# A change to a kernel

A Trainium2 kernel in Tile for eight cores. Each change is traced through the code before it is run; then its result is given, and at the end why.

## The inputs

From the reference program:

~~~python
kernel_name = 'mk_cond_resid_d2_seqx_r2_6e4bb0'
_drawn_inputs = setup_float32
def setup_float32(seed: int=0):
    np.random.seed(seed)
    _w = jnp.asarray
    def _rec_inputs():
        import jax
        import jax.numpy as jnp
        _rk = jax.random.key(0)
        x = -1.528e-05 + 0.9999 * jax.random.normal(jax.random.fold_in(_rk, 1), (128, 128, 512), jnp.float32)
        _lenS = 128 - jax.random.randint(jax.random.fold_in(_rk, 7), (128,), 0, max(1, 128 // 4) + 1, jnp.int32)
        _lenS2 = 128 - jax.random.randint(jax.random.fold_in(_rk, 8), (128,), 0, max(1, 128 // 4) + 1, jnp.int32)
        cond_1024 = -0.00608245 + 1.00131 * jax.random.normal(jax.random.fold_in(_rk, 11), (128, 512), jnp.float32)
        return (x, cond_1024)
    x, cond_1024 = _rec_inputs()
    def _L0_cond_setup():
        import jax, jax.numpy as jnp
        import numpy as np
        LATENT = 512
        key = jax.random.key(0)
        k1, k2, k3, k4 = jax.random.split(key, 4)
        B, T, D = (64, 256, LATENT)
        h_t = jax.random.normal(k1, (B, D), dtype=jnp.float32)
        z = jax.random.normal(k2, (B, T, D), dtype=jnp.float32)
        bound = 1.0 / np.sqrt(2 * D)
        W = jax.random.uniform(k3, (D, 2 * D), minval=-bound, maxval=bound, dtype=jnp.float32)
        b = jax.random.uniform(k4, (D,), minval=-bound, maxval=bound, dtype=jnp.float32)
        alpha = jnp.full((D,), 0.1, dtype=jnp.float32)
        return {'h_t': h_t, 'z': z, 'W': W, 'b': b, 'alpha': alpha}
    _L0_cond_all = _L0_cond_setup()
    _L0_cond_in = {k: v for k, v in _L0_cond_all.items() if k in ('W', 'b', 'alpha')}
    del _L0_cond_all
    def _L1_cond_setup():
        import jax, jax.numpy as jnp
        import numpy as np
        N, T, D, H = (64, 256, 512, 512)
        key = jax.random.key(0)
        k1, k2, k3, k4 = jax.random.split(key, 4)
        x = jax.random.normal(k1, (N, T, D), dtype=jnp.float32)
        h0 = jax.random.normal(k2, (N, H), dtype=jnp.float32)
        Wx = jax.random.normal(k3, (D, H), dtype=jnp.float32) / jnp.sqrt(jnp.float32(D))
        Wh = jax.random.normal(k4, (H, H), dtype=jnp.float32) / jnp.sqrt(jnp.float32(H))
        b = jnp.zeros((H,), dtype=jnp.float32)
        return {'x': x, 'h0': h0, 'Wx': Wx, 'Wh': Wh, 'b': b}
    _L1_cond_all = _L1_cond_setup()
    _L1_cond_in = {k: v for k, v in _L1_cond_all.items() if k in ('Wx', 'Wh', 'b')}
    del _L1_cond_all
    return {'x': x, 'cond_1024': cond_1024, 'L0_cond_W': _L0_cond_in['W'], 'L0_cond_b': _L0_cond_in['b'], 'L0_cond_alpha': _L0_cond_in['alpha'], 'L1_cond_Wx': _L1_cond_in['Wx'], 'L1_cond_Wh': _L1_cond_in['Wh'], 'L1_cond_b': _L1_cond_in['b']}
def setup_float32(seed=0):
    import zlib
    import numpy as np
    out = dict(_drawn_inputs(seed))
    spreads = {'L0_cond_alpha': (0.10000000149011612, 0.6), 'L1_cond_b': (0.0, 0.1)}
    factors = {'L0_cond_b': 26.719}
    for name, (base, spread) in spreads.items():
        noise = np.random.default_rng([zlib.crc32(name.encode()), seed]).standard_normal(out[name].shape)
        drawn = base * np.exp(spread * noise) if base else spread * noise
        out[name] = jnp.asarray(drawn.astype(out[name].dtype))
    for name, factor in factors.items():
        out[name] = (out[name] * factor).astype(out[name].dtype)
    return out
def setup_inputs():
    return {k: jnp.asarray(v).astype(jnp.bfloat16) for k, v in setup_float32(0).items()}
~~~

## The kernel

This version passes the check below.

~~~python
from concourse import bass, mybir
F32 = mybir.dt.float32
BF = mybir.dt.bfloat16
ACTF = mybir.ActivationFunctionType
ALU = mybir.AluOpType
ENG = mybir.EngineType
T = 128
NB = 16
D = 512
B = 16
LAG = 5
def input_shard_spec():
    return {
        "x": (("core_a", "core_b", "hbm"), None, None),
        "cond_1024": (("core_a", "core_b", "hbm"), None),
    }
def kernel(tc, ins, outs):
    nc = tc.nc
    out = outs[0]
    x = ins["x"]
    pe, act, dve, pool, sp = nc.tensor, nc.scalar, nc.vector, nc.gpsimd, nc.sync
    pid = nc.sync.partition_id()
    is0 = pid == 0
    from contextlib import ExitStack
    es = ExitStack()
    with es:
        cst = es.enter_context(tc.tile_pool(name="cst", bufs=1))
        recvp = es.enter_context(tc.tile_pool(name="recvp", bufs=1))
        ring = es.enter_context(tc.tile_pool(name="ring", bufs=1))
        psum = es.enter_context(tc.tile_pool(name="psum", bufs=1, space=bass.MemoryType.PSUM))
        ident = cst.tile([128, 128], BF, name="ident")
        wT = cst.tile([128, 8, 512], BF, name="wT")
        wx = cst.tile([128, 4, 512], BF, name="wx")
        wh = cst.tile([128, 4, 512], BF, name="wh")
        wnat = [cst.tile([128, 1024], BF, name=f"wnat{o}") for o in range(4)]
        zeros = cst.tile([128, 512], BF, name="zeros")
        condn = cst.tile([16, 512], BF, name="condn")
        small = cst.tile([12, 128], BF, name="small")
        cols = cst.tile([128, 12], F32, name="cols")
        leak = cst.tile([128, 4, 16], F32, name="leak")
        b1rep = cst.tile([128, 2, 4, 16], BF, name="b1rep")
        b0rep = cst.tile([128, 4, 8, 16], BF, name="b0rep")
        warm = cst.tile([128, 8], F32, name="warm")
        hinit = cst.tile([128, 4, 16], BF, name="hinit")
        GRP = ((0, 1), (1, 3), (3, 4))
        sg = [cst.tile([128, 16 * (b - a), 2], F32, name=f"sg{a}") for a, b in GRP]
        recv = [recvp.tile([128, 8, 512], BF, name=f"recv{j}") for j in range(NB)]
        def ptile(shape, dt, tag, bufs=1):
            return psum.tile(shape, dt, name=tag, tag=tag, bufs=bufs)
        def rtile(shape, dt, tag, bufs):
            return ring.tile(shape, dt, name=tag, tag=tag, bufs=bufs)
        u1 = ptile([128, 4, 8, 1, 16], F32, "u1")
        u2 = [ptile([128, 8, 2, 16], F32, f"u2{r}") for r in range(2)]
        u3 = ptile([128, 4, 8, 1, 16], F32, "u3")
        wbank = [ptile([128, 2, 4, 4, 16], F32, f"w{r}") for r in range(2)]
        def u_blk(g, j):
            if g == 1:
                return u2[j % 2]
            return (u1, u2, u3)[g][:, j % 4]
        def u_m(m, j):
            g, mm = ((0, 0), (1, 0), (1, 1), (2, 0))[m]
            return u_blk(g, j)[:, :, mm, :]
        xs_t = {}
        def load_x(j, eng=None):
            t = rtile([128, 512], BF, "xs", 4)
            (eng or sp).dma_start(out=t[:], in_=x[:, 8 * j:8 * j + 8, :].rearrange("b t d -> t b d"))
            xs_t[j] = t
        wf_t, w_t, xT_t, ZL_t, H0_t, X1_t, H1_t, YT_t, Y_t = ({} for _ in range(9))
        tt = ptile([128, 2, 4, 128], BF, "tt")
        def in_transpose(j, c):
            if c == 0:
                xT_t[j] = rtile([128, 4, 8, 16], BF, "xT", 4)
            pe.transpose(tt[:, 0, c, :], xs_t[j][:, 128 * c:128 * c + 128], ident[:])
        def in_evac(j, c, n=1):
            dve.tensor_copy(xT_t[j][:, c:c + n].rearrange("p c t b -> p c (t b)"), tt[:, 0, c:c + n, :])
        def zfill(j, c):
            if c == 0:
                ZL_t[j] = rtile([128, 8, 4, 16, 2], F32, "ZL", 3)
            pool.tensor_copy(ZL_t[j][:, :, c, :, 0], xT_t[j][:, c, :, :])
        def ubias(j, m, eng=None):
            (dve.tensor_copy if eng is None else eng.copy)(u_m(m, j), b0rep[:, m])
        def proj0(j, m, k):
            pe.matmul(u_m(m, j), wT[:, 4 + k, 128 * m:128 * m + 128], xT_t[j][:, k],
                      start=False, stop=False, skip_group_check=True)
        def wbias(q, h):
            if h == 0 and q not in w_t:
                wf_t[q] = wf_t[q % 2]
                w_t[q] = wf_t[q][:, 0]
            s = slice(2 * h, 2 * h + 2)
            dve.tensor_copy(w_t[q][:, s], b1rep[:])
        def proj1(q, m, k):
            j, h = divmod(q, 2)
            pe.matmul(w_t[q][:, :, m, :], wx[:, k, 128 * m:128 * m + 128],
                      X1_t[j][:, k, 4 * h:4 * h + 4, :],
                      start=False, stop=False, skip_group_check=True)
        def h0_prev(t, k):
            if t == 0:
                return hinit[:, k, :]
            j, i = divmod(t - 1, 8)
            return H0_t[j][:, k, i, :]
        def h1_prev(t, k):
            if t == 0:
                return hinit[:, k, :]
            j, i = divmod(t - 1, 8)
            return H1_t[j][:, k, i, :]
        def hl(t):
            j, i = divmod(t, 8)
            src = hinit[:] if t == 0 else H0_t[(t - 1) // 8][:, :, (t - 1) % 8, :]
            dve.tensor_tensor(ZL_t[j][:, i, :, :, 1], src, leak[:], ALU.mult)
        def mm0(t, k, m):
            j, i = divmod(t, 8)
            pe.matmul(u_m(m, j)[:, i, :], wT[:, k, 128 * m:128 * m + 128], h0_prev(t, k),
                      start=False, stop=False, skip_group_check=True)
        PH1 = [(0, 0), (0, 1), (0, 2), (0, 3)]
        PH2 = [(1, 0), (2, 0), (1, 1), (2, 1)]
        PH3 = [(3, 0), (3, 1), (1, 2), (2, 2), (3, 2), (1, 3), (2, 3), (3, 3)]
        v3 = None
        def l0_sig(t):
            j, i = divmod(t, 8)
            for g, (a, b) in enumerate(GRP):
                act.activation(sg[g][:, :, 1], u_blk(g, j)[:, i].rearrange("p c b -> p (c b)"), ACTF.Sigmoid)
        def l0_scan(t, vt):
            j, i = divmod(t, 8)
            for g, (a, b) in enumerate(GRP):
                dve.tensor_tensor_scan(vt[g][:].rearrange("p n w -> p (n w)"),
                                       sg[g][:].rearrange("p n w -> p (n w)"),
                                       ZL_t[j][:, i, a:b].rearrange("p c b w -> p (c b w)"),
                                       0.0, ALU.mult, ALU.add)
        def l0_tanh(t, vt):
            j, i = divmod(t, 8)
            if i == 0:
                H0_t[j] = rtile([128, 4, 8, 16], BF, "H0", 3)
            for g, (a, b) in enumerate(GRP):
                act.activation(H0_t[j][:, a:b, i, :], vt[g][:, :, 1].rearrange("p (c b) -> p c b", c=b - a), ACTF.Tanh)
        def x1add(a, b):
            j, i = divmod(a, 8)
            if i == 0:
                X1_t[j] = rtile([128, 4, 8, 16], BF, "X1", 4)
            s = slice(i, i + b - a)
            pool.tensor_tensor(X1_t[j][:, :, s, :], xT_t[j][:, :, s, :], H0_t[j][:, :, s, :], ALU.add)
        def mm1(t, m, k):
            q, i = divmod(t, 4)
            pe.matmul(w_t[q][:, i, m, :], wh[:, k, 128 * m:128 * m + 128], h1_prev(t, k),
                      start=False, stop=False, skip_group_check=True)
        def l1_act(t):
            q, i = divmod(t, 4)
            j, i8 = divmod(t, 8)
            if i8 == 0:
                H1_t[j] = rtile([128, 4, 8, 16], BF, "H1", 3)
            act.activation(H1_t[j][:, :, i8, :], w_t[q][:, i, :, :], ACTF.Tanh)
        def ysum(a, b):
            j, i = divmod(a, 8)
            if i == 0:
                YT_t[j] = rtile([128, 4, 8, 16], BF, "YT", 3)
            s = slice(i, i + b - a)
            pool.tensor_tensor(YT_t[j][:, :, s, :], X1_t[j][:, :, s, :], H1_t[j][:, :, s, :], ALU.add)
        def out_pe(j, c):
            if c == 0:
                Y_t[j] = rtile([128, 512], BF, "Y", 3)
            pe.transpose(tt[:, 1, c, :], YT_t[j][:, c].rearrange("p t b -> p (t b)"), ident[:])
        def out_evac(j, c):
            dve.tensor_copy(Y_t[j][:, 128 * c:128 * c + 128], tt[:, 1, c, :])
        cc = es.enter_context(tc.collective(replica_groups=[list(range(8))], shared_outs=[r[:] for r in recv], sems=NB))
        def send(j):
            inc = cc.remote_dma_broadcast_einops(recv[j][:], Y_t[j][:], remote_sem=cc.sems[j], repeat="R p f -> S p R f")
            cc.wait_inc(cc.sems[j], inc, acquire=[recv[j][:]])
        def store(j):
            for r in range(8):
                sp.dma_start(out=out[16 * r:16 * r + 16, 8 * j:8 * j + 8, :].rearrange("b t d -> t b d"),
                             in_=recv[j][:, r, :], cond=is0)
        def zero_bank(tile, n=1, w=512):
            for _ in range(n):
                pe.matmul(tile, zeros[:, 0:128], zeros[:, 0:w], start=True, stop=False, skip_group_check=True)
        W = ins["L0_cond_W"]
        with tc.manual_schedule(engines={ENG.PE, ENG.Activation, ENG.DVE, ENG.Pool}):
            sp.dma_start(out=wnat[0][:], in_=W[0:128, :])
            act.dma_start(out=wnat[1][:], in_=W[128:256, :])
            load_x(0)
            act.dma_start(out=wnat[2][:], in_=W[256:384, :])
            sp.dma_start(out=small[0:4, :], in_=ins["L0_cond_b"][:].rearrange("(c p) -> c p", c=4))
            act.dma_start(out=condn[:], in_=ins["cond_1024"][:, :])
            sp.dma_start(out=wnat[3][:], in_=W[384:512, :])
            dve.memset(zeros[:], 0.0)
            dve.memset(ident[:], 1.0)
            pool.affine_select(out=ident[:], in_=ident[:], pattern=[[-1, 128]], compare_op=ALU.is_equal,
                               fill=0.0, base=0, channel_multiplier=1)
            act.activation(warm[:], zeros[:, 0:8], ACTF.Sigmoid)
            sp.dma_start(out=small[4:8, :], in_=ins["L0_cond_alpha"][:].rearrange("(c p) -> c p", c=4))
            sp.dma_start(out=small[8:12, :], in_=ins["L1_cond_b"][:].rearrange("(c p) -> c p", c=4))
            load_x(1)
            sp.dma_start(out=wx[:], in_=ins["L1_cond_Wx"][:, :].rearrange("(k p) o -> p k o", p=128))
            load_x(2)
            sp.dma_start(out=wh[:], in_=ins["L1_cond_Wh"][:, :].rearrange("(k p) o -> p k o", p=128))
            for g in range(3):
                dve.memset(sg[g][:], 0.0)
            for u in (u1, u3):
                zero_bank(u[:].rearrange("p r t c b -> p (r t c b)"), 2)
            for u in u2:
                zero_bank(u[:].rearrange("p t c b -> p (t c b)"), 1, 256)
            def wtr(o, hf):
                n = 2 * o + 1 - hf
                pt = ptile([128, 2, 4, 128], BF, "v3") if n % 3 == 2 else \
                    wbank[n % 3][:].bitcast(BF).rearrange("p a t m b -> p (a t m b)").rearrange(
                        "p (a c n) -> p a c n", a=2, c=4)
                for kk in range(4):
                    pe.transpose(pt[:, 0, kk, :], wnat[o][:, 128 * (4 * hf + kk):128 * (4 * hf + kk) + 128], ident[:])
                (dve.tensor_copy if hf else act.copy)(wT[:, 4 * hf:4 * hf + 4, 128 * o:128 * o + 128], pt[:, 0])
            def pr(m):
                for k in range(4):
                    proj0(0, m, k)
            wtr(0, 1)
            wtr(0, 0)
            wtr(1, 1)
            for c in range(4):
                in_transpose(0, c)
            in_evac(0, 0, 4)
            for c in range(4):
                zfill(0, c)
            wtr(1, 0)
            pc = tt[:].rearrange("p a c n -> p a (c n)")
            for c in range(4):
                pe.transpose(pc[:, 1, 16 * c:16 * c + 16], condn[:, 128 * c:128 * c + 128], ident[:16, :16])
            pe.transpose(pc[:, 1, 64:76], small[:], ident[:12, :12])
            dve.tensor_copy(hinit[:].rearrange("p c b -> p (c b)"), pc[:, 1, 0:64])
            dve.tensor_copy(cols[:], pc[:, 1, 64:76])
            dve.tensor_copy(b0rep[:].rearrange("p m t b -> p m (t b)"), cols[:, 0:4].unsqueeze(2).to_broadcast([128, 4, 128]))
            for m in range(4):
                ubias(0, m, act)
            dve.tensor_scalar(leak[:], cols[:, 4:8].unsqueeze(2).to_broadcast([128, 4, 16]), -1.0, 1.0, ALU.mult, ALU.add)
            wtr(2, 1)
            wtr(2, 0)
            pr(0)
            pr(1)
            hl(0)
            wtr(3, 1)
            wtr(3, 0)
            pr(2)
            pr(3)
            dve.tensor_copy(b1rep[:], cols[:, 8:12].unsqueeze(1).unsqueeze(3).to_broadcast([128, 2, 4, 16]))
            for q in (0, 1):
                wf_t[q] = wbank[q]
                w_t[q] = wf_t[q][:, 0]
                zero_bank(wf_t[q][:].rearrange("p a t m b -> p (a t m b)"))
            for t in range(T + 24):
                j, i = divmod(t, 8)
                i4 = t % 4
                if i == 0 and j + 3 < NB:
                    load_x(j + 3)
                if i4 == 3 and t < T:
                    x1add(t - 3, t)
                late = [(0, 3)] if i == 7 else []
                ev = []
                if t < T:
                    for km in PH1:
                        if km not in late:
                            mm0(t, *km)
                c = i // 2
                if t < 2:
                    for cc_ in (2 * t, 2 * t + 1):
                        in_transpose(1, cc_)
                    ev.append(lambda t=t: in_evac(1, 2 * t, 2))
                elif j == 0 and i in (2, 3, 4, 5):
                    in_transpose(2, i - 2)
                    ev.append(lambda i=i: in_evac(2, i - 2))
                elif j > 0 and i % 2 == 0 and j + 2 < NB:
                    in_transpose(j + 2, c)
                    ev.append(lambda j=j, c=c: in_evac(j + 2, c))
                if i % 2 == 1 and j >= 2 and j - 2 < NB:
                    out_pe(j - 2, c)
                    ev.append(lambda j=j, c=c: out_evac(j - 2, c))
                if t < T:
                    for km in PH2 + PH3 + late:
                        mm0(t, *km)
                    v3 = ptile([128, 16, 2], F32, "v3")
                    vt = [rtile([128, 16, 2], F32, "v1", 1), rtile([128, 32, 2], F32, "v2", 1), v3]
                    l0_sig(t)
                    if j + 1 < NB and i in (1, 2, 5):
                        ubias(j + 1, (1, 2, 5).index(i), act)
                    l0_scan(t, vt)
                    l0_tanh(t, vt)
                    if j + 1 < NB and i == 6:
                        ubias(j + 1, 3, act)
                    if i4 in (2, 3):
                        wbias(t // 4, i4 - 2)
                    if t + 1 < T:
                        hl(t + 1)
                for e in ev:
                    e()
                if t > 0 and i4 == 0 and t <= T:
                    x1add(t - 1, t)
                la, lb = [], []
                s = t - LAG
                if 0 <= s < T:
                    la = [lambda m=m, k=k: mm1(s, m, k) for m in range(4) for k in range(4)]
                if i4 in (0, 1):
                    q = t // 4 - 1
                    if 0 <= q < T // 4:
                        lb = [lambda m=m, k=k: proj1(q, m, k) for m in (2 * i4, 2 * i4 + 1) for k in range(4)]
                elif j + 1 < NB:
                    m = (2, 3, 6, 7).index(i)
                    lb = [lambda k=k: proj0(j + 1, m, k) for k in range(4)]
                if t < 17:
                    need = (1600 if t < LAG else 1280) - 256 - 16 * len(la) - (64 if i4 in (0, 1) else 128) * len(lb)
                    need -= 256 if t < 2 else 128 if (t < 6 or t % 2 == 0) else 0
                    dz = wf_t[1 if t < LAG else (t - LAG) // 4][:, 1].rearrange("p t m b -> p (t m b)")
                    while need > 0:
                        n = min(need, 128)
                        lb.append(lambda n=n, dz=dz: pe.matmul(dz[:, 0:n], zeros[:, 0:128], zeros[:, 0:n], start=False, stop=False,
                                                        skip_group_check=True))
                        need -= n
                head = 8 if i4 == 0 else 9 if i == 2 else 13 if i == 7 else 0
                for f in la[:head]:
                    f()
                la = la[head:]
                na, nb = len(la), len(lb)
                ia = 0
                for ib in range(nb):
                    upto = (ib * na) // nb
                    for f in la[ia:upto]:
                        f()
                    ia = max(ia, upto)
                    lb[ib]()
                for f in la[ia:]:
                    f()
                if 0 <= s < T:
                    l1_act(s)
                if j + 1 < NB and i4 in (0, 2):
                    zfill(j + 1, i // 2)
                q = t // 4 - 2
                if 0 <= q < T // 4 and i4 in (1, 3):
                    a = 4 * q + (0 if i4 == 1 else 2)
                    ysum(a, a + 2)
                if i == 7 and j >= 2 and j - 2 < NB:
                    send(j - 2)
                    store(j - 2)
~~~

## The check

Each version is built for the chip and then run in the instruction-level simulator with its race detector on. The run must end, and the outputs must be finite and agree with the reference within bounds. A version can fail by a data race, a semaphore race, a deadlock, NaN or inf, wrong values, a read of memory that it has not written, or a refusal by the build. The simulator fills memory that was never written with NaN and refuses most reads of bytes that still belong to an earlier tile. Tile gives a tile its slot at its first write; tiles of one tag take their slots in the order in which the code first writes them, while other ready work may be reordered; a deadlock over slots is found when the kernel is built. The race detector takes semaphore waits and drains, with what follows from them, as order. Queue order serves between TensorE's matmuls and transposes, except in the row-tile case below; on another engine it does not order a compute instruction's write after an earlier compute instruction's read, whatever the distance. It also counts as data races, when nothing orders them, two engines on one PSUM bank and 32-partition quadrant, reads included; two matmuls from different row tiles of one tiling mode into one bank and quadrant; and two Pool instructions in which different Q7 cores both read or both write the same 16 partitions, the cores being counted from each operand's start partition. A wait on an engine's compute instruction covers its earlier compute instructions. Most reads of SBUF or PSUM bytes last written under another tensor's name are refused, padding included.

## Change 1, to the kernel above

~~~diff
--- before.py
+++ after.py
@@ -241,7 +241,8 @@
                 wf_t[q] = wbank[q]
                 w_t[q] = wf_t[q][:, 0]
                 zero_bank(wf_t[q][:].rearrange("p a t m b -> p (a t m b)"))
-            for t in range(T + 24):
+            hole, evac = [], []
+            for t in range(T + 25):
                 j, i = divmod(t, 8)
                 i4 = t % 4
                 if i == 0 and j + 3 < NB:
@@ -254,19 +255,23 @@
                     for km in PH1:
                         if km not in late:
                             mm0(t, *km)
+                for f in hole:
+                    f()
+                hole = []
                 c = i // 2
+                tr = []
                 if t < 2:
                     for cc_ in (2 * t, 2 * t + 1):
-                        in_transpose(1, cc_)
+                        tr.append(lambda cc_=cc_: in_transpose(1, cc_))
                     ev.append(lambda t=t: in_evac(1, 2 * t, 2))
                 elif j == 0 and i in (2, 3, 4, 5):
-                    in_transpose(2, i - 2)
+                    tr.append(lambda i=i: in_transpose(2, i - 2))
                     ev.append(lambda i=i: in_evac(2, i - 2))
                 elif j > 0 and i % 2 == 0 and j + 2 < NB:
-                    in_transpose(j + 2, c)
+                    tr.append(lambda j=j, c=c: in_transpose(j + 2, c))
                     ev.append(lambda j=j, c=c: in_evac(j + 2, c))
                 if i % 2 == 1 and j >= 2 and j - 2 < NB:
-                    out_pe(j - 2, c)
+                    tr.append(lambda j=j, c=c: out_pe(j - 2, c))
                     ev.append(lambda j=j, c=c: out_evac(j - 2, c))
                 if t < T:
                     for km in PH2 + PH3 + late:
@@ -284,8 +289,9 @@
                         wbias(t // 4, i4 - 2)
                     if t + 1 < T:
                         hl(t + 1)
-                for e in ev:
+                for e in evac:
                     e()
+                evac = ev
                 if t > 0 and i4 == 0 and t <= T:
                     x1add(t - 1, t)
                 la, lb = [], []
@@ -295,13 +301,22 @@
                 if i4 in (0, 1):
                     q = t // 4 - 1
                     if 0 <= q < T // 4:
-                        lb = [lambda m=m, k=k: proj1(q, m, k) for m in (2 * i4, 2 * i4 + 1) for k in range(4)]
-                elif j + 1 < NB:
-                    m = (2, 3, 6, 7).index(i)
-                    lb = [lambda k=k: proj0(j + 1, m, k) for k in range(4)]
+                        lb = [lambda q=q, n=n: proj1(q, n // 4, n % 4) for n in (range(0, 9) if i4 == 0 else range(9, 16))]
+                        if i4 == 0:
+                            hole, lb = lb[7:], lb[:7]
+                if j + 1 < NB and i4 > 0:
+                    m = (2, 3, 6, 7).index(i + (i4 == 1))
+                    pj = [lambda j=j, m=m, k=k: proj0(j + 1, m, k) for k in range(4)]
+                    if i4 == 1:
+                        hole = pj[:1]
+                    elif i4 == 2:
+                        lb, hole = pj[1:3], pj[3:]
+                    else:
+                        lb, hole = pj[:3], pj[3:]
                 if t < 17:
                     need = (1600 if t < LAG else 1280) - 256 - 16 * len(la) - (64 if i4 in (0, 1) else 128) * len(lb)
                     need -= 256 if t < 2 else 128 if (t < 6 or t % 2 == 0) else 0
+                    need -= 128
                     dz = wf_t[1 if t < LAG else (t - LAG) // 4][:, 1].rearrange("p t m b -> p (t m b)")
                     while need > 0:
                         n = min(need, 128)
@@ -320,7 +335,7 @@
                         f()
                     ia = max(ia, upto)
                     lb[ib]()
-                for f in la[ia:]:
+                for f in la[ia:] + tr:
                     f()
                 if 0 <= s < T:
                     l1_act(s)
@@ -330,6 +345,6 @@
                 if 0 <= q < T // 4 and i4 in (1, 3):
                     a = 4 * q + (0 if i4 == 1 else 2)
                     ysum(a, a + 2)
-                if i == 7 and j >= 2 and j - 2 < NB:
-                    send(j - 2)
-                    store(j - 2)
+                if i == 0 and j >= 3 and j - 3 < NB:
+                    send(j - 3)
+                    store(j - 3)
~~~

### Trace

1. The hunks, in order.
 - Before the loop: lists `hole` and `evac`; the loop bound goes from T+24 to T+25.
 - After PH1: `for f in hole: f()`, then `hole = []`. The `in_transpose` and `out_pe` calls move into the list `tr`. These touch `tt`, tags "xT" and "Y", `xs_t` and `YT_t`.
 - The PSUM-to-SBUF copies run from `evac`, which holds the previous trip's `ev`.
 - proj1 is split 9/7 with two held back; proj0 starts at i4 == 1 with one item held. These touch the w banks and u banks. The filler `need` loses 128.
 - `tr` runs after `la[ia:]`, at the end of the trip's PE work.
 - `send`/`store` move from i == 7 with j-2 to i == 0 with j-3. These touch `recv`, `Y_t` and `cc.sems`.

2. Loop bound and sends. Does the last block still leave? `send(j - 3)` for j-3 = 15 needs j = 18, i = 0, so t = 144; the range ends at t = 152. The last `out_pe(15, 3)` is at j = 17, i = 7, t = 143, in `tr`. Its `out_evac(15, 3)` runs from `evac` at t = 144, above the send. The first send is at t = 24: `out_evac(0, 3)` was queued at t = 23 and runs at t = 24 before it. Blocks 0 to 15 are each sent once, with the same `cc.sems[j]`. Nothing is lost.

3. Lambdas. `tr.append(lambda j=j, c=c: ...)` and the `pj` and proj1 lambdas bind their values by default argument. `hole` is bound to lists of such lambdas and emptied after use, so a value from a later trip cannot leak in.

4. proj1 split. At i4 == 0, n = 0..8: `lb[:7]` runs at once, and n = 7, 8 go to `hole`. At i4 == 1 the hole runs after PH1, then n = 9..15 run: all 16 products. Is w read too early? With t = 4q+5, s = 4q, so `l1_act(4q)` is issued after the loop over `la` and `lb` of that same trip. All sixteen come before the first activation of that quarter, and `wbias(q, ...)` was issued at t = 4q+2 and 4q+3. Sound.

5. proj0 split. At i = 1 the index is (2,3,6,7).index(2) = 0, and `hole = pj[:1]` is m = 0, k = 0. At i = 2 come k = 1, 2, then k = 3 in the hole. At i = 3, m = 1: k = 0..2, then k = 3 in the hole at i = 4. At i = 5, 6, 7 the same happens for m = 2 and 3. Each `ubias` is issued before its first product: m = 0 at i = 1 against the hole at i = 2; m = 1 at i = 2 against i = 3; m = 2 at i = 5 against the hole at i = 6; m = 3 at i = 6 against i = 7. The product m = 3, k = 3 of block j+1 runs at its t = 8(j+1) after PH1, before `l0_sig(t)` reads the bank. All accumulate with `start=False`, so by the Trainium skill's page "PSUM — Partial Sum Buffer" they add where the bits are set, and TensorE writes land in issue order. Order among the additions does not matter.

6. proj0 inputs in block 0. Chunks 0, 1 of xT[1] are transposed at t = 0 and copied by `evac` at t = 1; chunks 2, 3 are transposed at t = 1 and copied at t = 2. The hole at t = 2 reads k = 0, copied at t = 1. `lb` at t = 2 reads k = 1, 2, after that trip's `evac`. k = 3 is read at t = 3. Every read finds its copy earlier in the code.

7. Another reader of xT is `zfill`: `pool.tensor_copy(ZL_t[j][:, :, c, :, 0], xT_t[j][:, c, :, :])`, called by `if j + 1 < NB and i4 in (0, 2): zfill(j + 1, i // 2)`. This hunk is unchanged. Is its source copied in time?
 - Middle trip, t = 8: `zfill(2, 0)`. xT[2] was transposed at t = 2..5 and copied at t = 3..6. Fine.
 - Later, `zfill(j+1, 0)` at i = 0 of block j: the chunks of j+1 were transposed in block j-1 at i = 0, 2, 4, 6 and copied at i = 1, 3, 5, 7. Fine.
 - t = 2: `zfill(1, 1)` reads chunk 1, copied at t = 1. Fine.
 - t = 0: `zfill(1, 0)` reads xT[1] chunk 0. In the old order `ev` ran `in_evac(1, 0, 2)` inside trip 0, ahead of it. Now `evac` is `[]` on trip 0, and the copy is stored by `evac = ev`, to run at t = 1.

8. Following that place. On trip 0, `tr` runs `in_transpose(1, 0)`, which does `xT_t[1] = rtile(..., "xT", 4)`, so the Python name exists and no KeyError stops the code. The transpose writes `tt`, not xT[1]. Then Pool reads `xT_t[1][:, 0]`. The only writer of xT[1] is `in_evac`, issued afterwards on DVE. Can Tile reorder the copy in front? Dependencies follow the code's order of accesses: the read has no earlier writer, and the later write becomes a write after that read, so it waits for the read. DVE and Pool are also under `manual_schedule`. The prologue wrote xT[0] only, under its own tile, so nothing has put bytes under this tile's name. The 512 bytes per partition of chunk 0 are unwritten when read.

9. Rings, for completeness. xT[j+2] is first copied at i = 1 of block j into the slot of xT[j-2], whose last `x1add` was at t = 8(j-1). Y[j]'s first copy also shifts by one trip, and the send of block j-3 is issued a trip later than its old place, while Y[j] is first written at t = 8(j+2)+2, after the send of j-3 at t = 8j. No cycle over slots shows.

10. Weighing. The holds, the splits and the later sends all close. The one fault is certain on every schedule: at t = 0 `zfill(1, 0)` reads a chunk whose copy has moved to t = 1. The forecast is a refused read of never-written memory. Had that read been allowed, NaN would pass into ZL[1] and on through the scan. How the builder treats a tile read before its first write is not printed; the read of unwritten bytes is what the lines show.

Verdict before the run: it reads memory that it has not written, or goes out of bounds (chance of passing: 3 in 100).

### Result

The version read memory that it had not written, or went out of bounds.

~~~text
concourse.bass_interp.WorkerFailure: Worker process crashed during simulation: 1 (exit code 1), 2 (exit code 1), 3 (exit code 1), 4 (exit code 1), 5 (exit code 1), 6 (exit code 1), 7 (exit code 1), 8 (exit code 1)
Worker 1 raised RuntimeError: Attempt to read data for sbuf tensor xT_311 (id: 51) accessed memory that's uninitialized
(The other workers' errors are in this exception's `raised`, and on stderr.)
~~~

## Trying a fix

Steps 7 and 8 of the trace already found this fault. The message's sbuf tensor `xT_311` (id: 51) fits `xT_t[1]`: `zfill(1, 0)` reads its chunk 0 on trip 0, while `evac` copies it on trip 1. The repair makes that one read on trip 1, keeping the held copies.

~~~diff
--- before.py
+++ after.py
@@ -340,5 +340,5 @@
                 if 0 <= s < T:
                     l1_act(s)
-                if j + 1 < NB and i4 in (0, 2):
+                if j + 1 < NB and (t == 1 or (t > 0 and i4 in (0, 2))):
                     zfill(j + 1, i // 2)
                 q = t // 4 - 2
~~~

On trip 1 `in_evac(1, 0, 2)` stands above `zfill(1, 0)`, which still creates `ZL_t[1]` before `zfill(1, 1)` on trip 2 and `hl(8)` on trip 7. Chunks 2 and 3 are copied on trip 2 and read on trips 4 and 6. No tile is added, and the first writes of tag "ZL" keep their order. What remains is a second fault in the moved transposes, held products or later sends; none shows on recounting. Chance of passing: 90 in 100.

The patched version passed the check.

The run confirms the cause and the patch; the patched version was not run on a chip. It cures the fault: the fill of chunk 0 now follows `in_evac(1, 0, 2)` on trip 1, and all later fills stay where they were. It gives up one trip of lead for that fill and no part of the change. The pass covers the patched version as a whole, so no hunk of the change was tested alone.

## Why change 1 failed

The check's rule decides the case: the simulator refuses most reads of memory that was never written, this Pool copy's read of `xT_t[1]` included. In the earlier passing kernel, `for e in ev: e()` made the copy inside trip 0, ahead of `zfill(1, 0)`, and so protected the read.

A chip would be harmed as well (not run): by the code, Pool would put stale SBUF bytes into chunk 0 of `ZL_t[1]`, and `l0_scan` uses them from step 8 on.

The trace in hindsight. The forecast was right, and for the right cause, found in step 7 and followed to the read in step 8.

Step 8 has one false number: "The 512 bytes per partition of chunk 0". Chunk 0 of `[128, 4, 8, 16]` BF is 8 × 16 × 2 = 256 bytes; the whole tile is 1024.

Step 10 left open how the builder treats a tile read before its first write. The result settles that: the build went through and the simulator refused the read. The pass of the patched version bears out steps 2 to 6 and 9, whose code it keeps.

To carry over. When a change defers a copy, check on every trip that each reader of the copied bytes still comes after the copy, including readers in lines that the change leaves alone. The first trips need their own check, because their lead is often shorter than in the steady loop.
